# A change to a kernel

A Trainium2 kernel in raw Bass. Each change is traced through the code before it is run; then its result is given, and at the end why.

## The inputs

From the reference program:

~~~python
kernel_name = 'mk_gnn_resnorm_d1_gnn_r8_8e77fd'
~~~

The reference program's inputs, by name, type and shape:

~~~text
x: float32 [12500, 128]
src: int32 [412500]
dst: int32 [412500]
edge_attr_64: float32 [412500, 64]
L0_gnn_Wn: float32 [128, 128]
L0_gnn_bn: float32 [128]
L0_gnn_Wq: float32 [128, 128]
L0_gnn_bq: float32 [128]
L0_gnn_Wk: float32 [128, 128]
L0_gnn_bk: float32 [128]
L0_gnn_Wv: float32 [128, 128]
L0_gnn_bv: float32 [128]
L0_gnn_We: float32 [64, 128]
L0_gnn_be: float32 [128]
L0_gnn_A1: float32 [384, 128]
L0_gnn_b1: float32 [128]
L0_gnn_A2: float32 [128, 8]
L0_gnn_b2: float32 [8]
L0_gnn_gamma: float32 [128]
L0_gnn_beta: float32 [128]
~~~

## The kernel

This version passes the check below. Parts that the changes do not touch are left out, as marked.

~~~python
from contextlib import ExitStack
import numpy as np
import concourse.bass as bass
from concourse import mybir
F32 = mybir.dt.float32
BF16 = mybir.dt.bfloat16
I32 = mybir.dt.int32
ALU = mybir.AluOpType
ACT = mybir.ActivationFunctionType
AX_X = mybir.AxisListType.X
RED = bass.bass_isa.ReduceOp
P = 128
GROUP = 512
TILES = GROUP // P
PAIR = 2 * GROUP
PT = PAIR // P
# ... lines 17 to 22 stand in the diff
KEY = 8192.0
OUT_MORE = P
BLOCK_LAG = 3
XA = 3
FIRST_PAIRS = 3
FIRST = 2 * FIRST_PAIRS
TURN_PAIRS = 4
RING = 2 * TURN_PAIRS
SRC_RING = 4
# ... lines 32 to 34 left out
def over_pairs(eng, pairs, blocks, pair_step, node_step):
# ... lines 36 to 42 left out
    full = blocks // halves
# ... lines 44 to 54 left out
    for i in range(full, with_nodes):
        iteration(i, True)
    with eng.Fori(with_nodes, total - 1) as i:
        iteration(i, False)
    iteration(total - 1, False)
# ... lines 60 to 66 stand in the diff
    DE = weT.shape[1]
    pairs = edges.shape[0]
    groups = 2 * pairs
    tiles = PT * pairs
    blocks = n_pad // P
    chunks = blocks // CHUNK
    CW = CHUNK * P
    assert chunks * CW == n_pad and D == P and 2 * DE == P and tiles < KEY and blocks <= MORE
    info_parts = P
    info_cols = dst_spans.shape[1] // GROUP
    turns = (pairs - FIRST_PAIRS) // TURN_PAIRS
    assert info_parts * info_cols >= groups and turns * TURN_PAIRS + FIRST_PAIRS == pairs
# ... lines 79 to 84 stand in the diff
        def sb(name, shape, dt):
            return ctx.enter_context(nc.sbuf_tensor(name, shape, dt))
        def ps(name, shape, dt):
            return ctx.enter_context(nc.psum_tensor(name, shape, dt))
        def sem(name):
            return ctx.enter_context(nc.semaphore(name))
        pk = sb("pk", [P, blocks + EXTRA, 3, P], BF16)
        xa = sb("xa", [P, XA, CW], F32)
        pk_rest = sb("pk_rest", [P, WIDE, CW], F32)
        w_in = sb("w_in", [P, 2, P], F32)
        we_in = sb("we_in", [P, 2, P], F32)
        a1_in = sb("a1_in", [P, 3, P], F32)
# ... lines 97 to 104 stand in the diff
        beta_row = sb("beta_row", [P, P], F32)
        w_fold = sb("w_fold", [P, 4, P], F32)
        bias_col = sb("bias_col", [P, 2], F32)
# ... lines 108 to 110 left out
        ident = sb("ident", [P, P], F32)
        before = sb("before", [P, P], F32)
# ... lines 113 to 115 left out
        info = sb("info", [1, groups, 4], I32)
        edge = sb("edge", [P, 2, GROUP], F32)
        dst_b = sb("dst_b", [P, 2, PAIR], I32)
        src_0 = sb("src_0", [P, FIRST * TILES], I32)
# ... lines 120 to 132 stand in the diff
        key = sb("key", [P, key_cols], F32)
# ... lines 134 to 146 left out
        node_st = sb("node_st", [P, 2, 6], F32)
# ... lines 148 to 153 stand in the diff
        span_row = score[0:1, 0:2 * groups].bitcast(I32).rearrange("a (g c) -> a g c", c=2)
# ... lines 155 to 172 stand in the diff
        s_bias_col = sem("bias_column_ready")
        s_fold = sem("weights_folded")
        s_folded = sem("folded_copied")
# ... lines 176 to 183 left out
        s_xa = [sem(f"nodes_loaded{i}") for i in range(XA)]
        s_table = sem("table_products")
        s_pk_hi = sem("pk_high_made")
        s_pk_rest = sem("pk_rest_made")
        s_pk_mid = sem("pk_mid_made")
        s_pk_lo = sem("pk_low_made")
# ... lines 190 to 195 left out
        s_src_0 = sem("first_src_loaded")
# ... lines 197 to 215 stand in the diff
        s_max = sem("maximum_ready")
# ... lines 217 to 246 left out
        s_node_out = sem("node_result_stored")
# ... lines 248 to 254 stand in the diff
            return eng.value_load(info[0:1, bass.ds(g, 1), n:n + 1].rearrange("a b c -> a (b c)"), min_val=0,
# ... lines 256 to 263 left out
        def row_of(eng, t, b, s):
            eng.dma_start(t[:, :], b.rearrange("(a n) -> a n", a=1).to_broadcast([P, b.shape[0]])).then_inc(s, 16)
# ... lines 266 to 270 left out
        def _(sp):
            sp.dma_start(w_in[:, 0, :], wqT).then_inc(s_first, 16)
            sp.dma_start(a1_in[:, :, :], A1.rearrange("(c p) n -> p c n", p=P)).then_inc(s_first, 16)
            sp.dma_start(src_0[:, :], src_first).then_inc(s_src_0, 16)
# ... lines 275 to 285 stand in the diff
                    for m in range(SRC_RING - 1):
                        src_load(m, m)
                    for n, b in enumerate((bq, bk, be, b1)):
                        sp.dma_start(bcols[:, n:n + 1], b.rearrange("(p a) -> p a", a=1)).then_inc(s_bias, 16)
# ... lines 290 to 296 stand in the diff
                    for t, b in ((bv_row, bv), (bn_row, bn), (gamma_row, gamma), (beta_row, beta)):
                        row_of(sp, t, b, s_late)
# ... lines 299 to 302 left out
                if c == info_cols + 6:
                    sp.wait_ge(s_span_out, 16)
                    sp.dma_start(span_row, span_dram[0:groups, :].rearrange("(a g) c -> a g c", a=1)).then_inc(
# ... lines 306 to 311 stand in the diff
                             dst_pairs[bass.ds(q, 1), :].to_broadcast([P, PAIR])).then_inc(s_dst[slot], 16)
                wait(sp, s_edge_used, q - 1)
                sp.dma_start(edge[:, slot, :], edges[bass.ds(q, 1), :, :].rearrange("a p n -> (a p) n")).then_inc(
                    s_edge[slot], 16)
            def node_step(i, u):
                if u == 1 and valid(i):
                    wait(sp, s_node_h, i)
                    sp.dma_start(node_x[:, :], x_blocks[bass.ds(i, 1), :, :].rearrange("a p n -> (a p) n")).then_inc(
                        s_node_x, 16)
                if u == 1 and valid(i - 1):
                    wait(sp, s_node_t, 4 * (i - 1))
# ... lines 323 to 325 left out
                if u == 0 and valid(i - 2):
                    wait(sp, s_node_y, i - 1)
                    sp.dma_start(y_blocks[bass.ds(i - 2, 1), :, :].rearrange("a p n -> (a p) n"),
                                 node_y[:, :]).then_inc(s_node_y_out, 16)
                if u == 0 and valid(i - 3):
                    wait(sp, s_node_o, i - 2)
                    sp.dma_start(out_blocks[bass.ds(i - 3, 1), :, :].rearrange("a p n -> (a p) n"),
                                 node_o[:, :]).then_inc(s_node_out, 16)
            def turn(i, w, nodes):
                for u in range(TURN_PAIRS):
                    n = FIRST_PAIRS + u
                    pair_step(n + TURN_PAIRS * i, n % 2, n // 2 + TURN_PAIRS // 2 * i)
                    if nodes:
# ... lines 339 to 345 stand in the diff
                    turn(SRC_RING * j + w, w, nodes)
            fours = turns // SRC_RING
            with_nodes = -(-(blocks + BLOCK_LAG) // (TURN_PAIRS // 2 * SRC_RING))
            full = blocks // (TURN_PAIRS // 2 * SRC_RING)
            for q in range(FIRST_PAIRS):
# ... lines 351 to 375 left out
        def _(pool):
# ... lines 377 to 379 left out
            pool.memset(ident[:, :], 0.0).then_inc(s_const, 1)
            pool.memset(ones_b[:, :], 1.0).then_inc(s_const, 1)
            pool.wait_ge(s_const, 3)
            pool.affine_select(out=ident[:, :], in_=ident[:, :], compare_op=ALU.not_equal, fill=1.0, base=0,
                               pattern=[[-1, P]], channel_multiplier=1).then_inc(s_const, 1)
            pool.affine_select(out=before[:, :], in_=ones_f[:, :], compare_op=ALU.is_gt, fill=0.0, base=0,
# ... lines 386 to 394 stand in the diff
            def turn(i, w, later):
# ... lines 396 to 402 stand in the diff
                    for k in range(TILES):
                        at = r * TILES + k
                        gather(rows[:, r, k, :], src_i[:, w, at:at + 1], s_rows[r])
# ... lines 406 to 413 left out
            pool.partition_all_reduce(cols[:, 7:8], cols[:, 6:7], P, RED.add).then_inc(s_counts, 1)
# ... lines 415 to 444 left out
        def _(act):
            act.dma_start(w_in[:, 1, :], wkT).then_inc(s_first, 16)
            def middle(c):
                act.wait_ge(s_pk_rest, c + 1)
                act.copy(pk[:, c * CHUNK:(c + 1) * CHUNK, 1, :],
# ... lines 450 to 457 stand in the diff
                table_step(c)
            middle(chunks - 1)
# ... lines 460 to 475 stand in the diff
                    act.wait_ge(s_node_m[n], b + 1)
# ... lines 477 to 482 stand in the diff
                               accum_out=cols[:, 13 + n:14 + n]).then_inc(s_exp, 1)
            act.wait_ge(s_left, 1)
            left = act.value_load(count_i[0:1, 0:1], min_val=1, max_val=tiles)
            with act.Fori(0, left) as i:
                for n in range(2):
                    act.wait_ge(s_seg_ln, 11 * i + (2, 9)[n])
                    act.activation(seg_m[:, n, 2:3], seg_m[:, n, 1:2], ACT.Sqrt, bias=cols[:, 12:13]).then_inc(
# ... lines 490 to 496 stand in the diff
            last.then_inc(s_fold, 1)
            def table_step(c):
                pe.wait_ge(s_xa[c % XA], 16 * (c // XA + 1))
# ... lines 500 to 513 stand in the diff
                    pe.matmul(fold[:, 3, :], we_in[:, 1, :], a1_in[:, 2, :], start=True, stop=True).then_inc(s_fold, 1)
            for c in range(chunks):
                table_step(c)
            pe.wait_ge(s_pk_lo, chunks)
# ... lines 518 to 534 stand in the diff
                    four = [rows_0[:, g, k, :] for k in range(TILES)]
# ... lines 536 to 553 stand in the diff
                    else:
                        word = word_of(pe, g)
# ... lines 556 to 563 stand in the diff
                            pe.wait_ge(s_extra, n_before + r + 1)
                            done = (first + r * EXTRA).with_bounds(min_val=0, max_val=blocks - 1)
# ... lines 566 to 584 stand in the diff
                        pe.wait_ge(s_late, 16 * NODE_WEIGHTS)
                    pe.wait_ge(s_node_x, 16 * (i + 1))
# ... lines 587 to 594 stand in the diff
            pe.wait_ge(s_soft, 5)
            for c in range(key_cols):
                last = pe.matmul(pre[1][0:key_parts, c:c + 1], nonzero[:, c * key_parts:(c + 1) * key_parts],
                                 ones_b[:, :], start=True, stop=True)
            last.then_inc(s_counts, 1)
            pe.wait_ge(s_left, 1)
            left = pe.value_load(count_i[0:1, 0:1], min_val=1, max_val=tiles)
            with pe.Fori(0, left) as i:
                pe.wait_ge(s_seg_x, 16 * i + 16)
                pe.wait_ge(s_seg, 10 * i + 3)
                pe.matmul(pre[0][:, 0:P], seg_x[:, :], seg_w[:, :], start=True, stop=True).then_inc(s_seg_mm, 1)
                pe.wait_ge(s_seg, 10 * i + 4)
                pe.matmul(pre[0][:, P:2 * P], seg_t[:, :], wv_sb[:, :], start=True, stop=False)
                pe.matmul(pre[0][:, P:2 * P], seg_w[:, :], bv_row[:, :], start=False, stop=True).then_inc(s_seg_mm, 1)
        @block.vector
        def _(dve):
            dve.memset(we_in[:, 0, DE:P], 0.0).then_inc(s_cast, 1)
            dve.memset(we_in[:, 1, 0:DE], 0.0).then_inc(s_cast, 1)
# ... lines 613 to 636 stand in the diff
                    for n, op in enumerate((ALU.min, ALU.max)):
                        dve.tensor_reduce(spans[:, n, c:c + 1], sv[:, c, :], AX_X, op).then_inc(s_span, 1)
                if c == info_cols:
                    spans_done()
                if c >= chunks - len(INFO_STEPS):
                    INFO_STEPS[c - chunks + len(INFO_STEPS)]()
# ... lines 643 to 649 stand in the diff
                    s_span, 1)
                dve.wait_ge(s_folded, 3)
                dve.tensor_scalar(bias_col[:, 1:2], bias_col[:, 0:1], SLOPE, None, ALU.mult).then_inc(s_bias_col, 1)
                dve.wait_ge(s_span, at + 1)
                dve.tensor_tensor(spans[:, 4, :], spans[:, 3, :], spans[:, 2, :], ALU.subtract).then_inc(s_span, 1)
                dve.wait_ge(s_span, at + 2)
                scale = (1 << 16) // EXTRA + (EXTRA > 1)
                dve.tensor_scalar(spans[:, 5, :], spans[:, 4, :], float(EXTRA - 1), float(scale), ALU.add,
                                  ALU.mult).then_inc(s_span, 1)
                dve.wait_ge(s_span, at + 3)
# ... lines 660 to 673 left out
            def words():
                dve.wait_ge(s_info, 4)
                dve.tensor_scalar(rounds_f, rounds_f, 1.0, float(MORE), ALU.min, ALU.mult).then_inc(
                    s_info, 1)
                dve.wait_ge(s_info, 5)
                dve.tensor_tensor(sums_f, rounds_f, info[:, :, 0], ALU.add).then_inc(s_info, 1)
            def double_words():
                dve.wait_ge(s_info, 6)
                dve.scalar_tensor_tensor(out=info[:, 0:groups - 1, 3], in0=sums_f[:, 1:groups], scalar=2.0 * MORE,
                                         in1=sums_f[:, 0:groups - 1], op0=ALU.mult, op1=ALU.add).then_inc(s_info, 1)
                dve.tensor_copy(info[:, groups - 1:groups, 3], sums_f[:, groups - 1:groups]).then_inc(s_info, 1)
# ... lines 685 to 691 stand in the diff
                                  ALU.add).then_inc(s_cast, 1)
                dve.wait_ge(s_cast, 6)
                dve.tensor_scalar(cols[:, 4:5], cols[:, 4:5], 3e38, None, ALU.mult).then_inc(s_cast, 1)
# ... lines 695 to 708 stand in the diff
                        n_extra, n_before = rounds_of(dve, g)
                        with dve.Fori(0, n_extra) as r:
                            dve.wait_ge(s_extra_used, n_before + r + 1)
                            done = (first + r * EXTRA).with_bounds(min_val=0, max_val=blocks - 1)
                            for w in range(EXTRA):
                                last = dve.tensor_scalar(extra[:, w, :], dst,
# ... lines 715 to 744 stand in the diff
                dve.wait_ge(s_node_st[n], b + 1)
# ... lines 746 to 751 left out
            def node_step(i, u):
# ... lines 753 to 766 left out
                if u == 1 and valid(i - 1):
                    b = i - 1
                    inverse(1, b)
                    wait(dve, s_node_out, 16 * b)
                    dve.tensor_scalar(node_o[:, :], node_t[:, :], node_m[:, 1, 0:1], node_m[:, 1, 3:4], ALU.subtract,
                                      ALU.mult).then_inc(s_node_o, 1)
                if u == 1 and valid(i):
                    if isinstance(i, int) and i == 0:
                        dve.wait_ge(s_late, 16 * NODE_WEIGHTS)
                    dve.wait_ge(s_node_h, i + 1)
                    wait(dve, s_node_y_out, 16 * i)
                    dve.tensor_tensor(node_y[:, :], node_ps[:, 0:P], bn_row[:, :], ALU.add).then_inc(s_node_y, 1)
# ... lines 779 to 791 stand in the diff
                                  ALU.min).then_inc(s_soft, 1)
            else:
                dve.memset(cols[:, 4:5], 0.0).then_inc(s_soft, 1)
            used = full + (n_edges % P > 0)
            if used < tiles:
                dve.memset(score[:, used:tiles], -3e38).then_inc(s_cast, 1)
# ... lines 798 to 800 left out
            dve.tensor_reduce(cols[:, 0:1], score[:, settled:tiles + 1], AX_X, ALU.max).then_inc(s_soft, 1)
# ... lines 802 to 824 left out
            with dve.Fori(0, left) as i:
# ... lines 826 to 857 left out
                for n, v in enumerate((seg_y, seg_x)):
                    at = 11 * i + 7 * n
# ... lines 860 to 865 left out
                    dve.wait_ge(s_seg_ln, at + 3)
                    dve.tensor_scalar((seg_x if n == 0 else seg_o)[:, :], v[:, :], seg_m[:, n, 0:1], seg_m[:, n, 3:4],
                                      ALU.subtract, ALU.mult).then_inc(s_seg_ln, 1)
                    if n == 0:
                        dve.wait_ge(s_seg_ln, at + 4)
                        dve.tensor_tensor(seg_x[:, :], seg_x[:, :], gamma_row[:, :], ALU.mult).then_inc(s_seg_ln, 1)
                        dve.wait_ge(s_seg_ln, at + 5)
                        dve.tensor_tensor(seg_x[:, :], seg_x[:, :], beta_row[:, :], ALU.add).then_inc(s_seg_ln, 1)
                        dve.wait_ge(s_seg_ln, at + 6)
                        dve.wait_ge(s_seg_xs, 16 * i + 16)
                        dve.tensor_tensor(seg_x[:, :], seg_x[:, :], seg_xs[:, :], ALU.add).then_inc(s_seg_ln, 1)
# ... lines 877 to 883 stand in the diff
    w = {k.replace("L0_gnn_", ""): np.asarray(v) for k, v in w.items()}
    n, d = x.shape
    e, de = edge_attr.shape
    step = P * CHUNK
    chunks = -(-n // step)
    pairs = -(-e // PAIR)
    pairs += (FIRST_PAIRS - pairs) % (TURN_PAIRS * SRC_RING)
    xp = np.pad(x, ((0, chunks * step - n), (0, 0)))
    ep = np.pad(edge_attr, ((0, pairs * PAIR - e), (0, 0)))
    sp, dp = (np.pad(a, (0, pairs * PAIR - e), mode="edge") for a in (src, dst))
# ... lines 894 to 899 stand in the diff
        "dst_pairs": dp.reshape(pairs, PAIR),
        "dst_spans": np.pad(dp, (0, -(-2 * pairs // P) * P * GROUP - pairs * PAIR), mode="edge").reshape(P, -1),
        "src_tiles": sp.reshape(pairs * PT, P),
        "dst_tiles": dp.reshape(pairs * PT, P),
        "wqT": w["Wq"].T, "wkT": w["Wk"].T, "weT": w["We"].T, "wv": w["Wv"], "wn": w["Wn"],
# ... lines 905 to 908 left out
def kernel(**inputs):
# ... lines 910 to 915 left out
    rows = arrays["in_x_rows_dram"].shape[0] + OUT_MORE
# ... lines 917 to 920 left out
~~~

## The check

Each version is built for the chip and then run in the instruction-level simulator with its race detector on. The run must end, and the outputs must be finite and agree with the reference within bounds. A version can fail by a data race, a semaphore race, a deadlock, NaN or inf, wrong values, a read of memory that it has not written, or a refusal by the build. The simulator fills memory that was never written with NaN and refuses most reads of bytes that still belong to an earlier tile.

## Change 1, to the kernel above

~~~diff
--- before.py
+++ after.py
@@ -17,6 +17,7 @@
 CHUNK = 4
 WIDE = 3
 EXTRA = 1
+QUAD = 4
 SLOPE = 0.2
 EPS = 1e-5
 MORE = 256
@@ -60,7 +61,7 @@
 def wait(eng, sem, value):
     if not isinstance(value, int) or value > 0:
         eng.wait_ge(sem, value)
-def build(nc, x_rows, x_blocks, edges, src_first, src_ring, dst_pairs, dst_spans, src_tiles, dst_tiles, wqT, wkT, weT, wv, wn,
+def build(nc, x_rows, x_blocks, x_chunks, edges, src_first, src_ring, dst_pairs, dst_spans, src_tiles, dst_tiles, wqT, wkT, weT, wv, wn,
           bn, bq, bk, bv, be, A1, b1, A2, b2, gamma, beta, out, n_edges):
     n_pad, D = x_rows.shape
     H = A2.shape[1]
@@ -79,6 +80,7 @@
     assert (turns - SRC_RING) % SRC_RING == 0 and info_cols + 8 < chunks
     key_parts = largest_divisor(tiles, P)
     key_cols = tiles // key_parts
+    pq_dram = nc.dram_tensor("pq_dram", (n_pad, D), F32).ap()
     y_dram = nc.dram_tensor("y_dram", (n_pad + P, D), F32).ap()
     span_dram = nc.dram_tensor("span_dram", (info_parts * info_cols, 2), I32).ap()
     with ExitStack() as ctx:
@@ -97,8 +99,9 @@
         wv_sb = sb("wv_sb", [P, P], F32)
         wn_sb = sb("wn_sb", [P, P], F32)
         a2_sb = sb("a2_sb", [P, H], F32)
+        a2_wide = sb("a2_wide", [P, QUAD, P], F32)
+        b2_cols = sb("b2_cols", [P, 2], F32)
         bcols = sb("bcols", [P, 4], F32)
-        b2_row = sb("b2_row", [P, H], F32)
         bv_row = sb("bv_row", [P, P], F32)
         bn_row = sb("bn_row", [P, P], F32)
         gamma_row = sb("gamma_row", [P, P], F32)
@@ -120,13 +123,12 @@
         src_i = sb("src_i", [P, SRC_RING, RING * TILES], I32)
         rows_0 = sb("rows_0", [P, FIRST, TILES, P], F32)
         rows = sb("rows", [P, RING, TILES, P], F32)
-        xt = sb("xt", [P, 2, GROUP], F32)
         onehot = sb("onehot", [P, 2, GROUP], BF16)
         extra = sb("extra", [P, EXTRA, GROUP], BF16)
         sloped = sb("sloped", [P, 2, GROUP], F32)
-        hidden = sb("hidden", [P, 2, GROUP], F32)
-        head_b = sb("head_b", [P, PT, H], F32)
-        head_l = sb("head_l", [P, PT, H], F32)
+        hidden = sb("hidden", [P, QUAD, GROUP], F32)
+        head_s = sb("head_s", [P, GROUP], F32)
+        head_l = sb("head_l", [P, GROUP], F32)
         score = sb("score", [P, tiles + 1], F32)
         pace = sb("pace", [P, PACE], F32)
         cols = sb("cols", [P, 16], F32)
@@ -148,6 +150,7 @@
         node_m = sb("node_m", [P, 2, 4], F32)
         pk_words = pk[:, :, :, :].rearrange("p b c n -> p (b c n)").bitcast(F32)
         span_at = (blocks + EXTRA) * 3 * P // 2 - info_cols * GROUP
+        assert pairs % 2 == 1 and pairs > 5
         assert (info_cols + 3) * CHUNK * 3 * P // 2 <= span_at
         span_in = pk_words[0:info_parts, span_at:span_at + info_cols * GROUP].bitcast(I32)
         assert 2 * groups <= 2 * GROUP * 2 and 4 * groups <= tiles + 1
@@ -155,18 +158,18 @@
         rounds_f = score[0:1, 2 * groups:3 * groups]
         sums_f = score[0:1, 3 * groups:4 * groups]
         zeros_f = hidden[0:1, :, :].rearrange("a h n -> a (h n)")[:, 0:groups]
+        pq_sb = rows[:, 0:WIDE, :, :]
         nonzero = rows[:, :, :, :].rearrange("p r k n -> p (r k n)").bitcast(BF16)[:, 0:tiles]
         seg_words = xa[:, :, :].rearrange("p s n -> p (s n)")
         seg_x, seg_w, seg_s, seg_t, seg_o, seg_y, seg_xs = (seg_words[:, i * P:(i + 1) * P] for i in range(7))
         seg_row = seg_words[:, 7 * P:8 * P].bitcast(I32)
-        turned_all = ps("turned", [P, 2, 512], F32)
-        turned = [turned_all[:, i, :] for i in range(2)]
-        pre_all = ps("pre", [P, 2, 512], F32)
-        pre = [pre_all[:, i, :] for i in range(2)]
-        spare = ps("spare", [P, 512], F32)
-        node_ps = ps("node_ps", [P, 512], F32)
-        wide = [pre[0], pre[1], spare[:, :]]
-        heads = [ps(f"heads{i}", [P, 512], F32) for i in range(2)]
+        banks = ps("banks", [P, 8, 512], F32)
+        pre = [banks[:, i, :] for i in range(QUAD)]
+        heads = [banks[:, 4 + i, :] for i in range(2)]
+        turned = banks[:, 6, :]
+        node_ps = banks[:, 7, :]
+        wide = [banks[:, 2 * i:2 * i + 2, :].rearrange("p b (j t d) -> p (b j) t d", j=2, t=2) for i in range(WIDE)]
+        fold_ps, bias_ps = banks[:, 6, :], banks[:, 7, 0:1]
         s_weights = sem("weights_loaded")
         s_passed = sem("passed")
         s_const = sem("constants_made")
@@ -197,19 +200,23 @@
         s_src = [sem(f"src_loaded{i}") for i in range(SRC_RING)]
         s_rows_0 = [sem(f"first_rows_gathered{i}") for i in range(FIRST)]
         s_rows = [sem(f"rows_gathered{i}") for i in range(RING)]
-        s_turned = sem("rows_turned")
+        s_added = sem("rows_added")
         s_pace = sem("pool_paused")
-        s_xt = sem("turned_rows_copied")
+        s_pq = sem("source_products_copied")
+        s_pq_out = [sem(f"source_products_stored{i}") for i in range(WIDE)]
         s_edge_used = sem("edges_used")
         s_onehot = sem("onehot_ready")
+        s_onehot_used = sem("onehot_used")
         s_extra = sem("extra_onehots_ready")
         s_extra_used = sem("extra_onehots_used")
-        s_pre = sem("pre_ready")
         s_sloped = sem("sloped_ready")
         s_hidden = sem("hidden_ready")
         s_heads = sem("heads_ready")
-        s_head_b = sem("heads_biased")
+        s_head_s = sem("heads_sloped")
         s_head_l = sem("heads_relued")
+        s_head_t = sem("heads_turned")
+        s_b2_zero = sem("head_biases_cleared")
+        s_wide_a2 = sem("wide_head_weights_made")
         s_score = sem("scores_ready")
         s_soft = sem("softmax_steps")
         s_max_part = sem("part_of_maximum_ready")
@@ -248,7 +255,12 @@
         y_blocks = y_dram.rearrange("(b p) d -> b p d", p=P)
         out_blocks = out.rearrange("(b p) d -> b p d", p=P)
         x_row_blocks = x_rows.rearrange("(b p) d -> b p d", p=P)
-        EDGE_WEIGHTS, NODE_WEIGHTS = 4, 6
+        EDGE_WEIGHTS, NODE_WEIGHTS = 3 + QUAD, 6
+        quads = -(-pairs // 2)
+        def quad_of(q, u, i):
+            return q // 2 if isinstance(q, int) else (FIRST_PAIRS + u) // 2 + TURN_PAIRS // 2 * i
+        def quad_slot(q, u, back):
+            return ((q if u is None else FIRST_PAIRS + u) // 2 - back) % 2
         def valid(b):
             return not isinstance(b, int) or 0 <= b < blocks
         def info_of(eng, g, n, most):
@@ -275,11 +287,15 @@
             def src_load(m, slot):
                 sp.dma_start(src_i[:, slot, :], src_ring[bass.ds(m, 1), :, :].rearrange("a p n -> (a p) n")).then_inc(
                     s_src[slot], 16)
+            def products_out(c):
+                sp.wait_ge(s_pq, c + 1)
+                sp.dma_start(pq_dram[c * CW:(c + 1) * CW, :].rearrange("(j p) d -> p j d", p=P),
+                             pq_sb[:, c % WIDE, :, :]).then_inc(s_pq_out[c % WIDE], 16)
             def table_step(c):
                 wait(sp, s_table, c - XA + 1)
-                sp.dma_start(xa[:, c % XA, :].rearrange("p (j n) -> p j n", j=CHUNK),
-                             x_blocks[c * CHUNK:(c + 1) * CHUNK, :, :].rearrange("j p n -> p j n")).then_inc(
-                    s_xa[c % XA], 16)
+                sp.dma_start(xa[:, c % XA, :], x_chunks[c, :, :]).then_inc(s_xa[c % XA], 16)
+                if c >= XA:
+                    products_out(c - XA)
                 if c == 1:
                     sp.dma_start(span_in, dst_spans).then_inc(s_span_in, 16)
                 if c == 2:
@@ -290,7 +306,10 @@
                     sp.dma_start(we_in[:, 0, 0:DE], weT).then_inc(s_weights, 16)
                     sp.dma_start(we_in[:, 1, DE:P], weT).then_inc(s_weights, 16)
                     sp.dma_start(a2_sb[:, :], A2).then_inc(s_weights, 16)
-                    row_of(sp, b2_row, b2, s_weights)
+                    sp.wait_ge(s_b2_zero, 1)
+                    for j in range(QUAD):
+                        sp.dma_start(b2_cols[32 * j:32 * j + H, 0:1], b2.rearrange("(p a) -> p a", a=1)).then_inc(
+                            s_weights, 16)
                 if c == 3:
                     sp.dma_start(wv_sb[:, :], wv).then_inc(s_late, 16)
                     sp.dma_start(wn_sb[:, :], wn).then_inc(s_late, 16)
@@ -306,6 +325,8 @@
                         s_span_row, 16)
             for c in range(chunks):
                 table_step(c)
+            for c in range(chunks - XA, chunks):
+                products_out(c)
             def pair_step(q, slot, turn):
                 wait(sp, s_hidden, 2 * q - 3)
                 sp.dma_start(dst_b[:, slot, :],
@@ -339,7 +360,7 @@
                         node_step(TURN_PAIRS // 2 * i + u // 2, u % 2)
                     if u == 2 and (not isinstance(i, int) or i + SRC_RING - 1 < turns):
                         if not isinstance(i, int) or i > 0:
-                            sp.wait_ge(s_turned, FIRST + RING * i)
+                            sp.wait_ge(s_added, FIRST + RING * i)
                         src_load(i + SRC_RING - 1, (w + SRC_RING - 1) % SRC_RING)
             def four_turns(j, nodes):
                 for w in range(SRC_RING):
@@ -386,9 +407,16 @@
                                pattern=[[-1, P]], channel_multiplier=1).then_inc(s_const, 1)
             pool.memset(key[:, :], 0.0).then_inc(s_const, 1)
             pool.memset(flag[:, :], 0.0).then_inc(s_const, 1)
+            for c in range(chunks):
+                pool.wait_ge(s_pk_mid, c + 1)
+                pool.tensor_tensor(pk[:, c * CHUNK:(c + 1) * CHUNK, 2, :],
+                                   pk_rest[:, c % WIDE, :].rearrange("p (j d) -> p j d", j=CHUNK),
+                                   pk[:, c * CHUNK:(c + 1) * CHUNK, 1, :], ALU.subtract).then_inc(s_pk_lo, 1)
             def gather(to, at, s):
-                pool.indirect_dma_start(to, None, x_rows, bass.IndirectOffsetOnAxis(at, 0)).then_inc(s, 16)
+                pool.indirect_dma_start(to, None, pq_dram, bass.IndirectOffsetOnAxis(at, 0)).then_inc(s, 16)
             pool.wait_ge(s_src_0, 16)
+            for n in range(WIDE):
+                pool.wait_ge(s_pq_out[n], 16 * ((chunks - n + WIDE - 1) // WIDE))
             for g in range(FIRST):
                 for k in range(TILES):
                     gather(rows_0[:, g, k, :], src_0[:, g * TILES + k:g * TILES + k + 1], s_rows_0[g])
@@ -396,7 +424,7 @@
                 pool.wait_ge(s_src[w], 16 * (i // SRC_RING + 1) if isinstance(i, int) else later)
                 for r in range(RING):
                     if not isinstance(i, int) or i > 0:
-                        pool.wait_ge(s_turned, FIRST + RING * i + r - RING + 1)
+                        pool.wait_ge(s_added, FIRST + RING * i + r - RING + 1)
                         wait(pool, s_pace, RING * i + r - RING)
                         pool.sem_inc(s_passed, 1)
                         pool.memset(pace[:, :], 0.0).then_inc(s_pace, 1)
@@ -450,8 +478,7 @@
                          pk_rest[:, c % WIDE, :].rearrange("p (j d) -> p j d", j=CHUNK)).then_inc(s_pk_mid, 1)
             def table_step(c):
                 act.wait_ge(s_table, c + 1)
-                act.copy(pk[:, c * CHUNK:(c + 1) * CHUNK, 0, :],
-                         wide[c % WIDE].rearrange("p (j d) -> p j d", j=CHUNK)).then_inc(s_pk_hi, 1)
+                act.copy(pk[:, c * CHUNK:(c + 1) * CHUNK, 0, :], wide[c % WIDE][:, :, 1, :]).then_inc(s_pk_hi, 1)
                 if c > 0:
                     middle(c - 1)
             for c in range(chunks):
@@ -460,16 +487,21 @@
             act.wait_ge(s_bias_col, 1)
             act.wait_ge(s_late, 16 * NODE_WEIGHTS)
             act.dma_start(y_dram[n_pad:n_pad + P, :], bn_row[:, :]).then_inc(s_y_init, 16)
+            def heads_slope(quad, slot):
+                act.wait_ge(s_heads, QUAD * quad + QUAD if not isinstance(quad, int) else
+                            min(QUAD * quad + QUAD, groups))
+                wait(act, s_head_l, quad)
+                act.activation(head_s[:, :], heads[slot], ACT.Identity, bias=b2_cols[:, 1:2],
+                               scale=SLOPE).then_inc(s_head_s, 1)
             def pair_step(q, slot, turn, u, i):
                 for h in range(2):
                     g = 2 * q + h
-                    act.wait_ge(s_turned, g + 1)
-                    wait(act, s_pre, g - 1)
-                    act.copy(xt[:, h, :], turned[h]).then_inc(s_xt, 1)
-                    act.wait_ge(s_pre, g + 1)
+                    act.wait_ge(s_added, g + 1)
                     wait(act, s_hidden, g - 1)
-                    act.activation(sloped[:, h, :], pre[h][:, :], ACT.Identity, bias=bias_col[:, 1:2],
+                    act.activation(sloped[:, h, :], pre[2 * slot + h], ACT.Identity, bias=bias_col[:, 1:2],
                                    scale=SLOPE).then_inc(s_sloped, 1)
+                if slot == 0 and (not isinstance(q, int) or q > 0):
+                    heads_slope(quad_of(q, u, i) - 1, quad_slot(q, u, 1))
             def node_step(i, u):
                 n, b = (1, i - 1) if u == 0 else (0, i)
                 if valid(b):
@@ -477,6 +509,7 @@
                     act.activation(node_m[:, n, 2:3], node_m[:, n, 1:2], ACT.Sqrt, bias=cols[:, 12:13]).then_inc(
                         s_node_sd[n], 1)
             over_pairs(act, pairs, blocks, pair_step, node_step)
+            heads_slope(quads - 1, (quads - 1) % 2)
             act.wait_ge(s_soft, 3)
             for n, (a, b) in enumerate(halves):
                 act.activation(score[:, a:b], score[:, a:b], ACT.Exp, bias=cols[:, 2:3], scale=1.0 / H,
@@ -490,7 +523,7 @@
                         s_seg_sd, 1)
         @block.tensor
         def _(pe):
-            fold = heads[0][:, 0:4 * P].rearrange("p (c n) -> p c n", c=4)
+            fold = fold_ps.rearrange("p (c n) -> p c n", c=4)
             pe.wait_ge(s_first, 48)
             for n in range(2):
                 last = pe.matmul(fold[:, n, :], w_in[:, n, :], a1_in[:, n, :], start=True, stop=True)
@@ -500,14 +533,16 @@
                 if c == 0:
                     pe.wait_ge(s_folded, 1)
                 wait(pe, s_pk_rest, c - WIDE + 1)
+                wait(pe, s_pq, c - WIDE + 1)
                 for j in range(CHUNK):
-                    last = pe.matmul(wide[c % WIDE][:, j * P:(j + 1) * P], xa[:, c % XA, j * P:(j + 1) * P],
-                                     w_fold[:, 1, :], start=True, stop=True)
+                    last = pe.matmul(wide[c % WIDE][:, j, :, :].rearrange("p t d -> p (t d)"),
+                                     xa[:, c % XA, j * P:(j + 1) * P],
+                                     w_fold[:, 0:2, :].rearrange("p t d -> p (t d)"), start=True, stop=True)
                 last.then_inc(s_table, 1)
                 if c == info_cols:
                     pe.wait_ge(s_bias, 64)
                     for n in range(3):
-                        pe.matmul(heads[1][:, 0:1], a1_in[:, n, :], bcols[:, n:n + 1], start=(n == 0), stop=(n == 2))
+                        pe.matmul(bias_ps, a1_in[:, n, :], bcols[:, n:n + 1], start=(n == 0), stop=(n == 2))
                     pe.wait_ge(s_weights, 16 * EDGE_WEIGHTS)
                     pe.wait_ge(s_cast, 2)
                     pe.matmul(fold[:, 2, :], we_in[:, 0, :], a1_in[:, 2, :], start=True, stop=True)
@@ -518,17 +553,25 @@
             pe.wait_ge(s_pk_mid, chunks)
             pe.wait_ge(s_pk_hi, chunks)
             pe.wait_ge(s_const, MADE)
+            pe.wait_ge(s_pq, chunks)
+            pe.wait_ge(s_wide_a2, 2 + QUAD)
             pe.wait_ge(s_folded, 3)
             pe.wait_ge(s_info, 8)
             pe.sem_inc(s_extra_used, 1)
             flat = pk[:, :, :, :].rearrange("p b c n -> p (b c n)")
-            def score_mm(h, slot):
+            def score_mm(g, j, quad, slot, last=False):
+                pe.wait_ge(s_hidden, g + 1)
+                if j == 0:
+                    wait(pe, s_head_l, quad - 1)
+                pe.matmul(heads[slot], a2_wide[:, j, :], hidden[:, j, :], start=(j == 0), stop=(j == QUAD - 1 or last),
+                          skip_group_check=True).then_inc(s_heads, 1)
+            def heads_turn(quad):
+                pe.wait_ge(s_head_l, quad + 1)
+                wait(pe, s_score, quad)
                 for k in range(TILES):
-                    at = (h * TILES + k) * H
-                    last = pe.matmul(heads[slot][:, at:at + H], hidden[:, h, k * P:(k + 1) * P], a2_sb[:, :],
-                                     start=True, stop=True)
-                last.then_inc(s_heads, 1)
-            def turn_rows(q, h, u, i):
+                    last = pe.transpose(turned[:, k * P:(k + 1) * P], head_l[:, k * P:(k + 1) * P], ident[:, :])
+                last.then_inc(s_head_t, 1)
+            def add_rows(q, h, slot, u, i):
                 g = 2 * q + h
                 if isinstance(q, int) and q < FIRST_PAIRS:
                     pe.wait_ge(s_rows_0[g], 64)
@@ -536,18 +579,18 @@
                 else:
                     pe.wait_ge(s_rows[2 * u + h], 64 * (i + 1))
                     four = [rows[:, 2 * u + h, k, :] for k in range(TILES)]
-                wait(pe, s_xt, g - 1)
                 for k in range(TILES):
-                    last = pe.transpose(turned[h][:, k * P:(k + 1) * P], four[k], ident[:, :])
-                last.then_inc(s_turned, 1)
+                    last = pe.matmul(pre[2 * slot + h][:, k * P:(k + 1) * P], four[k], ident[:, :], is_transpose=True,
+                                     start=False, stop=(k == TILES - 1), skip_group_check=True)
+                last.then_inc(s_added, 1)
             def pair_step(q, slot, turn, u, i):
                 for h in range(2):
                     g = 2 * q + h
-                    turn_rows(q, h, u, i)
+                    to = pre[2 * slot + h]
                     if h == 0:
                         pe.wait_ge(s_edge[slot], 16 * (turn + 1))
-                    wait(pe, s_hidden, g - 1)
-                    product = pe.matmul(pre[h][:, :], w_fold[:, 2 + h, :], edge[:, slot, :], start=True, stop=False,
+                    wait(pe, s_hidden, g - QUAD + 1)
+                    product = pe.matmul(to, w_fold[:, 2 + h, :], edge[:, slot, :], start=True, stop=False,
                                         skip_group_check=True)
                     if h == 1:
                         product.then_inc(s_edge_used, 1)
@@ -556,8 +599,9 @@
                     first, more = window_of(word, h)
                     pe.wait_ge(s_onehot, g + 1)
                     for c in range(3):
-                        pe.matmul(pre[h][:, :], flat[:, bass.ds(first * (3 * P) + c * P, P)], onehot[:, h, :],
-                                  start=False, stop=False, skip_group_check=True)
+                        last = pe.matmul(to, flat[:, bass.ds(first * (3 * P) + c * P, P)], onehot[:, h, :],
+                                         start=False, stop=False, skip_group_check=True)
+                    last.then_inc(s_onehot_used, 1)
                     with pe.If(more > 0):
                         n_extra, n_before = rounds_of(pe, g)
                         with pe.Fori(0, n_extra) as r:
@@ -566,19 +610,17 @@
                             for w in range(EXTRA):
                                 for c in range(3):
                                     at = done * (3 * P) + (1 + w) * 3 * P + c * P
-                                    last = pe.matmul(pre[h][:, :], flat[:, bass.ds(at, P)], extra[:, w, :],
+                                    last = pe.matmul(to, flat[:, bass.ds(at, P)], extra[:, w, :],
                                                      start=False, stop=False, skip_group_check=True)
                             last.then_inc(s_extra_used, 1)
-                    pe.wait_ge(s_xt, g + 1)
-                    pe.matmul(pre[h][:, :], w_fold[:, 0, :], xt[:, h, :], start=False, stop=True,
-                              skip_group_check=True).then_inc(s_pre, 1)
+                    add_rows(q, h, slot, u, i)
                     if h == 1:
-                        pe.wait_ge(s_hidden, g)
-                        wait(pe, s_head_b, q - 1)
-                        score_mm(0, slot)
+                        score_mm(2 * q, 2 * slot, quad_of(q, u, i), quad_slot(q, u, 0))
+                        if slot == 1 and (not isinstance(q, int) or q > 1):
+                            heads_turn(quad_of(q, u, i) - 1)
                     elif not isinstance(q, int) or q > 0:
-                        pe.wait_ge(s_hidden, g)
-                        score_mm(1, 1 - slot)
+                        back = 1 - slot
+                        score_mm(2 * q - 1, 2 * (1 - slot) + 1, quad_of(q, u, i) - back, quad_slot(q, u, back))
             def node_step(i, u):
                 if u == 0 and valid(i):
                     if isinstance(i, int) and i == 0:
@@ -587,8 +629,9 @@
                     wait(pe, s_node_y, i)
                     pe.matmul(node_ps[:, 0:P], node_x[:, :], wn_sb[:, :], start=True, stop=True).then_inc(s_node_h, 1)
             over_pairs(pe, pairs, blocks, pair_step, node_step)
-            pe.wait_ge(s_hidden, groups)
-            score_mm(1, (pairs - 1) % 2)
+            score_mm(groups - 1, (groups - 1) % QUAD, quads - 1, (quads - 1) % 2, True)
+            heads_turn(quads - 2)
+            heads_turn(quads - 1)
             pe.wait_ge(s_exp, 2)
             pe.matmul(pre[0][:, 0:1], ones_f[:, :], cols[:, 13:14], start=True, stop=False)
             pe.matmul(pre[0][:, 0:1], ones_f[:, :], cols[:, 14:15], start=False, stop=True).then_inc(s_total, 1)
@@ -613,24 +656,21 @@
             dve.wait_ge(s_iota, 2)
             dve.tensor_copy(iota_f[:, :], iota_i[:, :]).then_inc(s_cast, 1)
             dve.memset(cols[:, 12:13], EPS).then_inc(s_cast, 1)
+            dve.memset(a2_wide[:, :, :], 0.0).then_inc(s_wide_a2, 1)
+            dve.memset(b2_cols[:, :], 0.0).then_inc(s_b2_zero, 1)
             dve.memset(zeros_f, 0.0).then_inc(s_zeros, 1)
             dve.wait_ge(s_fold, 1)
-            fold = heads[0][:, 0:4 * P].rearrange("p (c n) -> p c n", c=4)
+            fold = fold_ps.rearrange("p (c n) -> p c n", c=4)
             dve.tensor_copy(w_fold[:, 0:2, :], fold[:, 0:2, :]).then_inc(s_folded, 1)
             sv = span_in.rearrange("p (g n) -> p g n", g=info_cols)
-            def low(c):
-                dve.wait_ge(s_pk_mid, c + 1)
-                dve.tensor_tensor(pk[:, c * CHUNK:(c + 1) * CHUNK, 2, :],
-                                  pk_rest[:, c % WIDE, :].rearrange("p (j d) -> p j d", j=CHUNK),
-                                  pk[:, c * CHUNK:(c + 1) * CHUNK, 1, :], ALU.subtract).then_inc(s_pk_lo, 1)
             def table_step(c):
                 dve.wait_ge(s_pk_hi, c + 1)
                 wait(dve, s_pk_lo, c - WIDE + 1)
                 dve.tensor_tensor(pk_rest[:, c % WIDE, :].rearrange("p (j d) -> p j d", j=CHUNK),
-                                  wide[c % WIDE].rearrange("p (j d) -> p j d", j=CHUNK),
+                                  wide[c % WIDE][:, :, 1, :],
                                   pk[:, c * CHUNK:(c + 1) * CHUNK, 0, :], ALU.subtract).then_inc(s_pk_rest, 1)
-                if c > 0:
-                    low(c - 1)
+                wait(dve, s_pq_out[c % WIDE], 16 * (c // WIDE))
+                dve.tensor_copy(pq_sb[:, c % WIDE, :, :], wide[c % WIDE][:, :, 0, :]).then_inc(s_pq, 1)
                 if c < info_cols:
                     if c == 0:
                         dve.wait_ge(s_span_in, 16)
@@ -643,7 +683,12 @@
             def spans_done():
                 dve.wait_ge(s_fold, 2)
                 dve.tensor_copy(w_fold[:, 2:4, :], fold[:, 2:4, :]).then_inc(s_folded, 1)
-                dve.tensor_tensor(bias_col[:, 0:1], heads[1][:, 0:1], bcols[:, 3:4], ALU.add).then_inc(s_folded, 1)
+                dve.tensor_tensor(bias_col[:, 0:1], bias_ps, bcols[:, 3:4], ALU.add).then_inc(s_folded, 1)
+                dve.wait_ge(s_weights, 16 * EDGE_WEIGHTS)
+                dve.wait_ge(s_wide_a2, 1)
+                for j in range(QUAD):
+                    dve.tensor_copy(a2_wide[:, j, 32 * j:32 * j + H], a2_sb[:, :]).then_inc(s_wide_a2, 1)
+                dve.tensor_scalar(b2_cols[:, 1:2], b2_cols[:, 0:1], SLOPE, None, ALU.mult).then_inc(s_wide_a2, 1)
                 at = 2 * info_cols
                 dve.wait_ge(s_span, at)
                 dve.tensor_scalar(spans[:, 2:4, :], spans[:, 0:2, :], 7, None, ALU.logical_shift_right).then_inc(
@@ -685,7 +730,6 @@
             INFO_STEPS = rounds, rounds_before, words, double_words
             for c in range(chunks):
                 table_step(c)
-            low(chunks - 1)
             dve.memset(pk[:, blocks:blocks + EXTRA, :, :], 0.0).then_inc(s_cast, 1)
             if n_edges % P:
                 dve.tensor_scalar(cols[:, 4:5], iota_f[:, 0:1], float(n_edges % P), -0.5, ALU.is_lt,
@@ -695,14 +739,13 @@
                 dve.wait_ge(s_cast, 7)
                 dve.tensor_scalar(cols[:, 4:5], cols[:, 4:5], 2.0, None, ALU.mult).then_inc(s_cast, 1)
             dve.wait_ge(s_info, 8)
-            dve.wait_ge(s_weights, 16 * EDGE_WEIGHTS)
             def windows(q, slot, turn, h, word, part):
                     g = 2 * q + h
                     dst = dst_b[:, slot, h * GROUP:(h + 1) * GROUP]
                     first, more = window_of(word, part)
                     if h == 0:
                         dve.wait_ge(s_dst[slot], 16 * (turn + 1))
-                    wait(dve, s_pre, g - 1)
+                    wait(dve, s_onehot_used, g - 1)
                     dve.tensor_scalar(onehot[:, h, :], dst, iota_f[:, bass.ds(first, 1)], None,
                                       ALU.is_equal).then_inc(s_onehot, 1)
                     with dve.If(more > 0):
@@ -715,30 +758,33 @@
                                                          iota_f[:, bass.ds(done + (1 + w), 1)], None,
                                                          ALU.is_equal)
                             last.then_inc(s_extra, 1)
-            def relu(g, h):
+            def relu(g, h, j):
                 dve.wait_ge(s_sloped, g + 1)
-                wait(dve, s_heads, g - 1)
-                dve.scalar_tensor_tensor(out=hidden[:, h, :], in0=pre[h][:, :], scalar=bias_col[:, 0:1],
+                wait(dve, s_heads, g - QUAD + 1)
+                dve.scalar_tensor_tensor(out=hidden[:, j, :], in0=pre[j], scalar=bias_col[:, 0:1],
                                          in1=sloped[:, h, :], op0=ALU.add, op1=ALU.max).then_inc(s_hidden, 1)
-            def scores(q, slot):
-                dve.wait_ge(s_heads, 2 * q + 2)
-                dve.tensor_tensor(head_b[:, :, :], heads[slot][:, 0:PT * H].rearrange("p (t h) -> p t h", h=H),
-                                  b2_row[:, None, :].to_broadcast([P, PT, H]), ALU.add).then_inc(s_head_b, 1)
-                dve.wait_ge(s_head_b, q + 1)
-                dve.scalar_tensor_tensor(out=head_l[:, :, :], in0=head_b[:, :, :], scalar=SLOPE, in1=head_b[:, :, :],
-                                         op0=ALU.mult, op1=ALU.max).then_inc(s_head_l, 1)
-                dve.wait_ge(s_head_l, q + 1)
-                dve.tensor_reduce(score[:, bass.ds(q * PT, PT)], head_l[:, :, :], AX_X, ALU.add).then_inc(s_score, 1)
+            def heads_relu(quad, slot):
+                dve.wait_ge(s_head_s, quad + 1)
+                wait(dve, s_head_t, quad)
+                dve.scalar_tensor_tensor(out=head_l[:, :], in0=heads[slot], scalar=b2_cols[:, 0:1], in1=head_s[:, :],
+                                         op0=ALU.add, op1=ALU.max).then_inc(s_head_l, 1)
+            def scores(quad, of=QUAD):
+                dve.wait_ge(s_head_t, quad + 1)
+                by_head = turned.rearrange("p (k j r) -> p j k r", k=TILES, j=QUAD)
+                dve.tensor_reduce(score[:, bass.ds(quad * (QUAD * TILES), of * TILES)].rearrange(
+                    "p (j k) -> p j k", k=TILES), by_head[:, 0:of, :, 0:H], AX_X, ALU.add).then_inc(s_score, 1)
             def pair_step(q, slot, turn, u, i):
                 word = word_of(dve, 2 * q + 1)
                 if not isinstance(q, int) or q > 0:
-                    relu(2 * q - 1, 1)
+                    relu(2 * q - 1, 1, 2 * (1 - slot) + 1)
+                if slot == 1 and (not isinstance(q, int) or q > 1):
+                    heads_relu(quad_of(q, u, i) - 1, quad_slot(q, u, 1))
+                if slot == 0 and (not isinstance(q, int) or q > 2):
+                    scores(quad_of(q, u, i) - 2)
                 windows(q, slot, turn, 1, word, 0)
-                relu(2 * q, 0)
+                relu(2 * q, 0, 2 * slot)
                 if not isinstance(q, int) or q < pairs - 1:
                     windows(q + 1, 1 - slot, turn + slot, 0, word, 1)
-                if not isinstance(q, int) or q > 0:
-                    scores(q - 1, 1 - slot)
             def moments(n, b, rows_of, waited):
                 waited()
                 dve.bn_stats(node_st[:, n, :], rows_of[:, :]).then_inc(s_node_st[n], 1)
@@ -779,13 +825,17 @@
                     moments(0, i, node_y, lambda: dve.wait_ge(s_node_y, i + 1))
             windows(0, 0, 0, 0, word_of(dve, 0), 0)
             over_pairs(dve, pairs, blocks, pair_step, node_step)
-            dve.wait_ge(s_score, pairs - 1)
+            done = QUAD * TILES * (quads - 2)
+            dve.wait_ge(s_score, quads - 2)
             full = n_edges // P
-            settled = min(full, (pairs - 1) * PT)
+            settled = min(full, done)
             dve.tensor_reduce(score[:, tiles:tiles + 1], score[:, 0:settled], AX_X, ALU.max).then_inc(s_max_part, 1)
-            relu(groups - 1, 1)
-            scores(pairs - 1, (pairs - 1) % 2)
-            dve.wait_ge(s_score, pairs)
+            relu(groups - 1, 1, (groups - 1) % QUAD)
+            heads_relu(quads - 2, (quads - 2) % 2)
+            scores(quads - 2)
+            heads_relu(quads - 1, (quads - 1) % 2)
+            scores(quads - 1, groups - QUAD * (quads - 1))
+            dve.wait_ge(s_score, quads)
             if n_edges % P:
                 dve.wait_ge(s_cast, 8)
                 dve.tensor_tensor(score[:, full:full + 1], score[:, full:full + 1], cols[:, 4:5],
@@ -877,7 +927,7 @@
                         dve.wait_ge(s_seg_ln, at + 7)
                 dve.wait_ge(s_seg_y_out, 16 * i + 16)
                 dve.wait_ge(s_seg_out, 16 * i + 16)
-_ROWS = ("x_rows", "x_blocks", "edges", "src_first", "src_ring", "dst_pairs", "dst_spans", "src_tiles", "dst_tiles", "wqT", "wkT",
+_ROWS = ("x_rows", "x_blocks", "x_chunks", "edges", "src_first", "src_ring", "dst_pairs", "dst_spans", "src_tiles", "dst_tiles", "wqT", "wkT",
          "weT", "wv", "wn", "bn", "bq", "bk", "bv", "be", "A1", "b1", "A2", "b2", "gamma", "beta")
 def lay_out(x, src, dst, edge_attr_64, **w):
     x, src, dst, edge_attr = (np.asarray(a) for a in (x, src, dst, edge_attr_64))
@@ -894,6 +944,7 @@
     arrays = {
         "x_rows": xp,
         "x_blocks": xp.reshape(chunks * CHUNK, P, d).transpose(0, 2, 1),
+        "x_chunks": xp.reshape(chunks, step, d).transpose(0, 2, 1),
         "edges": ep.reshape(pairs, 2, GROUP, de).transpose(0, 1, 3, 2).reshape(pairs, 2 * de, GROUP),
         "src_first": sp[:FIRST * GROUP].reshape(FIRST * TILES, P).T,
         "src_ring": sp[FIRST * GROUP:].reshape(-1, RING * TILES, P).transpose(0, 2, 1),
~~~

### Trace

1. Inventory of the diff, in order.
- `QUAD = 4`; a new argument `x_chunks`; DRAM scratch `pq_dram`.
- SBUF: `a2_wide`, `b2_cols`, `head_s` and a reshaped `head_l` added, `hidden` grown to four slots; `xt`, `b2_row`, `head_b` removed. `pq_sb` aliases `rows[:, 0:3]`.
- PSUM: one `banks` tensor. `pre` is banks 0-3, `heads` 4-5, `turned` (also `fold_ps`) 6, `node_ps` (also `bias_ps`) 7; `wide` covers 0-5.
- Semaphores: `s_turned`, `s_xt`, `s_pre`, `s_head_b` go; `s_added`, `s_pq`, `s_pq_out`, `s_onehot_used`, `s_head_s`, `s_head_t`, `s_b2_zero`, `s_wide_a2` come.
- SP: chunk load, `products_out`, four `b2` loads. Pool: the low parts of `pk`, gathers from `pq_dram`. ACT: `heads_slope`. PE: 256-column table products, `add_rows`, quad score matmuls, `heads_turn`. DVE: pq copies, `heads_relu`, `scores` per quad, new tail. Host: `x_chunks`.

2. Table shapes. Each `wide` entry is two banks, viewed `p (b j) t d`; j steps 256 words and b steps 512, so the merged step is uniform. Each matmul writes 256 fp32 in one bank. Two `start=True` matmuls share a bank, but the skill's PSUM page says only bits are cleared, not data, and neither accumulates. `x_chunks[c]` is [d, 512] and fits `xa[:, c % XA, :]`. Product 0 is `x @ w_fold[:,0]`, which the old code applied after the gather; product 1 is the old table.

3. Can PE overwrite a bank pair still being read? For chunk 3 it waits `s_pk_rest >= 1` and `s_pq >= 1`. DVE waits `s_pk_hi` before its two reads, so ACT's read of chunk 0 is over too. Chunk c and c-1 lie in different banks. Fold and bias banks 6 and 7 are outside `wide`, and the later fold writes follow `s_folded >= 1`. Closed.

4. Product stores. At c=3 DVE waits `s_pq_out[0] >= 16` before refilling slot 0; SP issues that store in its step 3 after `s_pq >= 1`. One store per slot semaphore is in flight, so counts are exact. Could SP block DVE? SP's step c stores chunk c-3, which is exactly what DVE step c needs, and the xa load before it needs only `s_table >= c-2`. The wait at `info_cols + 6` comes after stores that let DVE pass `info_cols`. The last three stores follow the loop. Pool waits `(chunks-n+2)//3` completions on each slot, the number of c with c%3=n, before any gather. That also frees the alias `rows[:, 0:3]`.

5. Low parts on Pool. `pool.wait_ge(s_pk_mid, c + 1)` follows ACT, which followed `s_pk_rest`, so both inputs are written. DVE refills a `pk_rest` slot after `s_pk_lo >= c-2`, covering chunk c-3. Operands are all SBUF. Writes into the span region start no earlier than chunk `info_cols + 3`, after DVE's span reads by the same chain.

6. Weights. `EDGE_WEIGHTS` is 7: weT twice, A2, four b2 loads. SP waits `s_b2_zero`, raised by DVE before its `s_fold` wait. Zeros in the other partitions of `b2_cols` therefore precede the loads. `s_wide_a2` totals 1 + 4 + 1 = 6, matching `2 + QUAD` at PE. Every partition of `a2_wide` and `b2_cols` is written, so unused head rows hold zero, not NaN.

7. The main bank handover. Group g uses `pre[g%4]`: slot = q%2, so index 2*slot+h. PE reuses it after `s_hidden >= g-3`, meaning relu(g-4) ended; that relu followed `s_sloped`, so ACT also ended. For g=4: `s_hidden >= 1`, relu(0) done. Edge product, one-hot products, extras and then `add_rows` run in PE order, and ACT reads after `s_added >= g+1`. Four 128-column transposes complete the 512 columns.

8. Does the transpose add? `is_transpose=True, start=False` is fp32, into columns the edge product just set. The Trainium skill says transposes of 1- or 2-byte elements never accumulate; that clause does not cover 4-byte ones, and it says an fp32 transpose sets the bits like a matmul. It does not state outright that an fp32 transpose adds. By the general flag rule, no `first_mm` and a set bit means add. This is a residual risk, not a fault shown. Operand order `four[k], ident` matches `transpose(out, in_, identity)`.

9. One-hot and ring waits. `onehot[:, h]` for g waits `s_onehot_used >= g-1`, so group g-2's three matmuls ended; extras read `extra`, not `onehot`. `s_added` counts one per group as `s_turned` did, so the row and src ring thresholds keep their meaning. `sloped` waits `s_hidden >= g-1`. DVE still runs window 2q-3 before relu(2q-4), so SP's `2 * q - 3` still covers `dst_b`.

10. Score quads. `score_mm` puts group j's heads into rows 32j onward; j=0 starts and the others add zeros elsewhere. `hidden[:, j]` is reused after `s_heads >= g-3`. Bank `heads[quad%2]` restarts after `s_head_l >= quad-1`, so quad-2 is finished. `quad_of` for register q is (3+u)//2 + 2i, equal to q//2; parity in `quad_slot` does not depend on i.

11. Cycle check at q=3, 4 and 5. PE at q=2, h=0 issues score_mm(3); ACT at q=2 runs heads_slope(0) with `s_heads >= 4`. DVE at q=3 does relu(5), heads_relu(0), window 7, relu(6). PE at q=3, h=1 does score_mm(6), then heads_turn(0), whose `s_head_l >= 1` is already issued. DVE at q=4 does relu(7), which needs only ACT, then scores(0) with `s_head_t >= 1`. At q=5 heads_turn(1) waits `s_score >= 1`, given at q=4. For an extra round in window(q+1, 0), PE may have to finish pair q, and relu(2q) and heads_relu precede that window. No cycle.

12. Tail with pairs=19: quads=10, groups=38. In the loop, DVE's last heads_relu (q=17) and scores (q=18) are quad 7, so `s_score` is 8 = quads-2 and `done` = 128. ACT ran heads_slope(8) at q=18. Then relu(37), heads_relu(8); PE does score_mm(37, j=1), heads_turn(8); DVE scores(8). ACT heads_slope(9) needs `s_heads >= 38` and `s_head_l >= 9`; heads_relu(9) needs `s_head_t >= 9`; heads_turn(9) needs `s_score >= 9`. All are met in order. scores(9, of=2) writes columns 144-151 and tiles is 152. `pairs % 2 == 1` holds because pairs is 3 mod 16.

13. Reduction layout. `turned` column k*128 + 32j + h becomes `p j k r` with r=32; the sum over 0:H lands at quad*16 + 4j + k, which is the tile number. DVE reads bank 6 only after the transposes, and the next transposes wait `s_score`. Growth in SBUF is a few KiB; some allocation lines are left out, so the total cannot be formed. PSUM is 8 banks before and after. Later uses of renamed tensors in left-out lines are not visible.

14. Weighing. No wait, bank or index was found to disagree. The riskiest new access is the fp32 transpose accumulating into `pre`; the `start=True` edge product over all 512 columns supports it, though the adding itself rests on the general rule. The gather from `pq_dram` is closed by the `s_pq_out` waits. The forecast is a pass, with wrong values or a build refusal at the transpose as the main alternatives.

Verdict before the run: it passes the check (chance of passing: 78 in 100).

### Result

The version passed the check.

## Why change 1 passed

A near version failed with a semaphore race:

~~~text
SemaphoreRace: DVE (I-10422) waits for semaphore $152 source_products_stored >= 16, which can be met by SP (I-77) (incremented it to 16) and also by SP (I-87) (incremented it to 32): on hardware the wait may pass after either.
~~~

From that version to this one:

~~~diff
--- before.py
+++ after.py
@@ -204,5 +204,5 @@
         s_pace = sem("pool_paused")
         s_pq = sem("source_products_copied")
-        s_pq_out = sem("source_products_stored")
+        s_pq_out = [sem(f"source_products_stored{i}") for i in range(WIDE)]
         s_edge_used = sem("edges_used")
         s_onehot = sem("onehot_ready")
@@ -291,5 +291,5 @@
                 sp.wait_ge(s_pq, c + 1)
                 sp.dma_start(pq_dram[c * CW:(c + 1) * CW, :].rearrange("(j p) d -> p j d", p=P),
-                             pq_sb[:, c % WIDE, :, :]).then_inc(s_pq_out, 16)
+                             pq_sb[:, c % WIDE, :, :]).then_inc(s_pq_out[c % WIDE], 16)
             def table_step(c):
                 wait(sp, s_table, c - XA + 1)
@@ -416,5 +416,6 @@
                 pool.indirect_dma_start(to, None, pq_dram, bass.IndirectOffsetOnAxis(at, 0)).then_inc(s, 16)
             pool.wait_ge(s_src_0, 16)
-            pool.wait_ge(s_pq_out, 16 * chunks)
+            for n in range(WIDE):
+                pool.wait_ge(s_pq_out[n], 16 * ((chunks - n + WIDE - 1) // WIDE))
             for g in range(FIRST):
                 for k in range(TILES):
@@ -669,5 +670,5 @@
                                   wide[c % WIDE][:, :, 1, :],
                                   pk[:, c * CHUNK:(c + 1) * CHUNK, 0, :], ALU.subtract).then_inc(s_pk_rest, 1)
-                wait(dve, s_pq_out, 16 * (c - WIDE + 1))
+                wait(dve, s_pq_out[c % WIDE], 16 * (c // WIDE))
                 dve.tensor_copy(pq_sb[:, c % WIDE, :, :], wide[c % WIDE][:, :, 0, :]).then_inc(s_pq, 1)
                 if c < info_cols:
~~~

The easiest place to break was the reuse of the three `pq_sb` slots. At c = 3 DVE overwrites slot 0, so the store of chunk 0 must have finished reading it.

In the near version all stores raised one `s_pq_out`, and DVE waited `16 * (c - WIDE + 1)`, which is 16 at c = 3. SP's store of chunk 1 needs `s_pq >= 2`, which DVE reaches before that wait, so the stores of chunks 0 and 1 can be in flight together. The message says the wait for 16 can be met by I-77 (to 16) and also by I-87 (to 32). These are likely the stores of chunks 0 and 1.

The passing version increments `s_pq_out[c % WIDE]` and waits `16 * (c // WIDE)`. The next store on semaphore 0 is chunk 3; it waits `s_pq >= 4`, and the copy that gives the fourth increment stands behind DVE's wait. Only chunk 0 can supply the 16. Pool waits each semaphore's full count, `16 * ((chunks - n + WIDE - 1) // WIDE)`, before it gathers.

The deciding rule comes from the message. The Trainium skill's DMA page gives the same ground: one semaphore per in-flight slot, because partial completions of two DMAs can fill one count. The near version on a chip: not run.

The trace in hindsight. Step 4 decided it: "One store per slot semaphore is in flight, so counts are exact." That is the property whose absence failed the near version, although step 14 ranked the transpose as riskier.

Step 11 is false in "relu(7), which needs only ACT": `wait(dve, s_heads, g - QUAD + 1)` also asks for `s_heads >= 4`. PE gives that with score_mm(3), issued at q = 2, so no cycle follows.

Step 8 rested the adding fp32 transpose on a general flag rule. The pass settles that the build accepts it and the simulator adds; for the chip it settles nothing. Step 12 used pairs = 19 as an assumed size, and step 13 left unseen lines and the SBUF total open. The pass settles those for the checked size.

To carry over. When a change adds stores that recycle a ring of SBUF slots, check whether two of them can be in flight on one semaphore when the refilling engine's wait counts only one of them; if so, give each slot its own semaphore and recount every wait on it.
